# A change to a kernel

A Trainium2 kernel in raw Bass. Each change is traced through the code before it is run; then its result is given, and at the end why.

## The inputs

The reference program's inputs, by name, type and shape:

~~~text
r_dense_features: float32 [512, 128]
ids: int32 [512, 26]
tbl_0: float32 [12500, 128]
tbl_1: float32 [1250, 128]
tbl_2: float32 [125000, 128]
tbl_3: float32 [1250, 128]
tbl_4: float32 [12500, 128]
tbl_5: float32 [12500, 128]
tbl_6: float32 [1000, 128]
tbl_7: float32 [1250, 128]
tbl_8: float32 [1250, 128]
tbl_9: float32 [1250, 128]
tbl_10: float32 [12500, 128]
tbl_11: float32 [1250, 128]
tbl_12: float32 [1000, 128]
tbl_13: float32 [1000, 128]
tbl_14: float32 [1250, 128]
tbl_15: float32 [12500, 128]
tbl_16: float32 [1250, 128]
tbl_17: float32 [1000, 128]
tbl_18: float32 [12500, 128]
tbl_19: float32 [1250, 128]
tbl_20: float32 [1000, 128]
tbl_21: float32 [1250, 128]
tbl_22: float32 [1000, 128]
tbl_23: float32 [1250, 128]
tbl_24: float32 [1000, 128]
tbl_25: float32 [12500, 128]
W_top1: float32 [607, 512]
b_top1: float32 [512]
W_top2: float32 [512, 256]
b_top2: float32 [256]
W_top3: float32 [256, 1]
~~~

## The kernel

This version passes the check below.

~~~python
from contextlib import ExitStack
import concourse.bass as bass
from concourse import mybir
P = 128
ALU = mybir.AluOpType
ACT = mybir.ActivationFunctionType
F32 = mybir.dt.float32
F32R = mybir.dt.float32r
I32 = mybir.dt.int32
Q = 4
QP = P // Q
LINE = 4
SAMPLES = 4
SLOT = P
PARTS = 4
CHUNKS = 8
DVE_CHUNKS = (3, 6)
PICKED = (5, 7)
SPREAD = 4
RAW = 2
def dlrm_tower(nc, dense, ids, ids_by_table, tables, W1, b1, W2, b2, W3, out):
    B, D = dense.shape
    F = len(tables)
    N = F + 1
    H1 = W1.shape[1]
    H2 = W2.shape[1]
    TILES = B // P
    M1, M2 = H1 // P, H2 // P
    GROUPS = P // SAMPLES // PARTS
    HB = P // PARTS
    fit = [f for f in range(F) if tables[f].shape[0] <= CHUNKS * P and tables[f].shape[0] % CHUNKS == 0]
    A0, A = PICKED
    picked = fit[-A0:] + fit[-A:-A0]
    K = tables[picked[0]].shape[0] // CHUNKS
    assert all(tables[f].shape[0] == K * CHUNKS for f in picked)
    gathered_tables = [[f for f in range(F) if f not in picked[:n]] for n in PICKED]
    lines = []
    for t in range(TILES):
        features = [1 + f for f in gathered_tables[t * 2 // TILES]]
        first = LINE - 1 if t == 0 else LINE
        lines += [(t, features[:first])]
        lines += [(t, features[i:i + LINE]) for i in range(first, len(features), LINE)]
    assert TILES == LINE
    def line_of(t, f):
        return next(k for k, (tile, features) in enumerate(lines) if tile == t and f in features)
    def lines_of(tiles):
        return sum(t < tiles for t, _ in lines)
    HALF_TURN = N // 2
    FOLD_K = 3
    FOLD_I = N // FOLD_K
    FOLD = FOLD_I * HALF_TURN
    WIDE = N + HALF_TURN + Q
    assert D == P and N + Q <= QP and N % 2 == 1 and FOLD_I * FOLD_K == N and FOLD <= P
    assert W1.shape[0] == 2 * D + N * (N - 1) // 2
    def first_pair_row(j):
        return D + j * N - j * (j + 1) // 2
    def runs(features):
        found, i = [], 0
        while i < len(features):
            step = features[i + 1] - features[i] if i + 1 < len(features) else 1
            n = 1
            while i + n < len(features) and features[i + n] == features[i] + n * step:
                n += 1
            if n == 2 and step > 1 and i + 2 < len(features):
                n, step = 1, 1
            found.append((i, features[i], step, n))
            i += n
        return found
    wrapped = [(j, max(j + HALF_TURN + 1, FOLD_I * k), min(N, FOLD_I * (k + 1)) - max(j + HALF_TURN + 1, FOLD_I * k))
               for j in range(HALF_TURN) for k in range(FOLD_K) if FOLD_I * (k + 1) > j + HALF_TURN + 1]
    W_PAIR_LOADS = N - 1 + len(wrapped)
    HALF = B // 2
    picks = [(0, a) for a in range(A0)] + [(1, a) for a in range(A)]
    splits = {i: a for i, (h, a) in enumerate(picks) if h == 0 or a >= A0}
    EARLY = A0 + 2
    TURN_AFTER = (0, 1, 3, 4)
    def first_phase():
        line = 0
        for i in range(EARLY):
            yield "pick", i
            if i == 0:
                yield "turn_dense", 0
            if i in TURN_AFTER:
                yield "turn", line
                line += 1
        while line < lines_of(1):
            yield "turn", line
            line += 1
    def later_phases():
        line, pick = lines_of(1), EARLY
        for t in range(TILES):
            parts = [("interact", PARTS * t + i) for i in range(PARTS)]
            before = [("layer3", t - 1)] if t else []
            after = [("layer3", t)] if t == TILES - 1 else []
            first = ["pick"] if t == 0 else []
            spare = ["turn"] if sum(tile == t + 1 for tile, _ in lines) > 5 else []
            work = [parts[0], *before, *first, parts[1], "pick", *spare, parts[2], "pick", parts[3],
                    "turn", "turn", ("dense", t), "turn", ("fold", t), "turn",
                    ("layer1_low", t), ("layer1_high", t), "turn",
                    ("layer2_low", t), "turn", ("layer2_high", t), *after]
            for w in work:
                if w == "pick":
                    if pick < len(picks) and (t > 0 or pick not in splits):
                        yield "pick", pick
                        pick += 1
                elif w == "turn":
                    if line < min(lines_of(t + 2), len(lines)):
                        yield "turn", line
                        line += 1
                else:
                    yield w
            assert line == min(lines_of(t + 2), len(lines))
    order = [*first_phase(), *later_phases()]
    def before(what, work):
        return sum(w == what for w, _ in order[:order.index(work)])
    LAST_LINE = lines_of(1) - 1
    pick_copied_by = ["act" if i % 2 else "dve" for i in range(len(picks))]
    with ExitStack() as ctx:
        def sb(name, shape, dt=F32):
            return ctx.enter_context(nc.sbuf_tensor(name, shape, dt))
        def psum(name, shape):
            return ctx.enter_context(nc.psum_tensor(name, shape, F32))
        def sem(name):
            return ctx.enter_context(nc.semaphore(name))
        ids_sb = sb("ids_sb", [P, TILES, F], I32)
        ids_spread = sb("ids_spread", [P, SPREAD, HALF], I32)
        dense_sb = sb("dense_sb", [P, TILES, D])
        rows = sb("rows", [P, 2, F - A0, D])
        raw = sb("raw", [K, RAW, CHUNKS, D])
        high = sb("high", [K, A, CHUNKS, D], F32R)
        low = sb("low", [K, A, CHUNKS, D], F32R)
        onehot = sb("onehot", [K, 2, CHUNKS, HALF], F32R)
        row_of = sb("row_of", [K, CHUNKS])
        minus_row_of = sb("minus_row_of", [K, CHUNKS])
        turned = sb("turned", [P, TILES, P, QP])
        z = sb("z", [P, N + 1, WIDE])
        folded = sb("folded", [P, N, HALF_TURN])
        pairs = sb("pairs", [FOLD, FOLD_K, P])
        ident = sb("ident", [P, P])
        zero = sb("zero", [P, 1])
        w_pairs = sb("w_pairs", [FOLD, FOLD_K, H1])
        w_dense = sb("w_dense", [P, 2, H1])
        w2 = sb("w2", [P, M1, H2])
        w3 = sb("w3", [P, M2])
        bias1 = sb("bias1", [P, M1])
        bias2 = sb("bias2", [P, M2])
        h1 = sb("h1", [P, M1, P])
        h2 = sb("h2", [P, M2, P])
        y = sb("y", [1, B])
        ps_turn = [psum(f"ps_turn{i}", [P, LINE, P]) for i in range(2)]
        ps_pairs = psum("ps_pairs", [P, QP, QP])
        ps_mlp = [psum(f"ps_mlp{i}", [P, LINE, P]) for i in range(2)]
        ps_row_of = psum("ps_row_of", [P, LINE, P])[0:K, 0, 0:CHUNKS]
        ps_last_h1 = psum("ps_last_h1", [P, LINE, P])
        ps_h1 = [ps_mlp[0][:, 0, :], ps_mlp[0][:, 1, :], ps_mlp[1][:, 0, :], ps_last_h1[:, 0, :]]
        ps_fold = ps_pairs[0:FOLD, 0:FOLD_K * P // QP, :].rearrange("p (k g) j -> p k (g j)", k=FOLD_K)
        ps_picked = [ps[:, 0:HALF // P, :] for ps in ps_mlp]
        ids0_loaded = sem("ids0_loaded")
        ids_loaded = sem("ids_loaded")
        dense_loaded = sem("dense_loaded")
        ident_zeroed = sem("ident_zeroed")
        constants_ready = sem("constants_ready")
        zero_ready = sem("zero_ready")
        gathered = [sem(f"gathered_{k}") for k in range(len(lines))]
        raw_loaded = [sem(f"raw_loaded_{i}") for i in range(RAW)]
        w_pairs_loaded = sem("w_pairs_loaded")
        w_dense_loaded = sem("w_dense_loaded")
        w_dense_summed = sem("w_dense_summed")
        w2_loaded = sem("w2_loaded")
        small_loaded = sem("small_loaded")
        pads_zeroed = sem("pads_zeroed")
        ids_ready = [sem(f"ids_ready_{i}") for i in range(SPREAD)]
        high_ready = sem("high_ready")
        low_ready = sem("low_ready")
        row_of_copied = sem("row_of_copied")
        onehot_dve = sem("onehot_dve")
        distance_act = sem("distance_act")
        onehot_act = sem("onehot_act")
        picked_ps = sem("picked_ps")
        picked_act = sem("picked_act")
        picked_dve = sem("picked_dve")
        turned_ps = sem("turned_ps")
        turned_act = sem("turned_act")
        turned_dve = sem("turned_dve")
        pairs_ps = sem("pairs_ps")
        square_ready = sem("square_ready")
        z_ready = sem("z_ready")
        folded_act = sem("folded_act")
        fold_ps = sem("fold_ps")
        pairs_act = sem("pairs_act")
        h1_ps = sem("h1_ps")
        h1_act = sem("h1_act")
        h1_dve = sem("h1_dve")
        h2_ps = sem("h2_ps")
        h2_act = sem("h2_act")
        h2_dve = sem("h2_dve")
        y_ps = sem("y_ps")
        y_ready = sem("y_ready")
        y_stored = sem("y_stored")
        def wait_picks(eng, n):
            for who, copied in (("act", picked_act), ("dve", picked_dve)):
                if who in pick_copied_by[:n]:
                    eng.wait_ge(copied, pick_copied_by[:n].count(who))
        def wait_lines(eng, n):
            eng.wait_ge(turned_act, 1 + n - (n > LAST_LINE))
            if n > LAST_LINE:
                eng.wait_ge(turned_dve, 1)
        def line_bank(k):
            return ps_turn[(k + 1) % 2]
        def copy_turned(copy, k):
            t, features = lines[k]
            for i, f, step, n in runs(features):
                last = copy(turned[:, t, :, f:f + step * (n - 1) + 1:step],
                            line_bank(k)[:, i:i + n, :].rearrange("d n b -> d b n"))
            return last
        def copy_picked(copy, i):
            h, a = picks[i]
            f = 1 + picked[a]
            tiles = slice(h * HALF // P, (h + 1) * HALF // P)
            return copy(turned[:, tiles, :, f], ps_picked[i % 2])
        def diagonals():
            return bass.AP(z, 1, [[(N + 1) * WIDE, P], [WIDE + 1, N], [1, HALF_TURN]])
        block = ctx.enter_context(nc.Block())
        @block.sync
        def _(sp):
            def spread_ids(i):
                if i >= SPREAD:
                    sp.wait_ge(onehot_dve, 2 * (i - SPREAD + 1))
                    sp.wait_ge(distance_act, i - SPREAD + 1)
                h, a = picks[i]
                f = picked[a]
                sp.dma_start(ids_spread[:, i % SPREAD, :],
                             ids_by_table[f:f + 1, h * HALF:(h + 1) * HALF].to_broadcast([P, HALF]),
                             ).then_inc(ids_ready[i % SPREAD], 16)
            def load_raw(a):
                if a >= RAW:
                    sp.wait_ge(low_ready, a - RAW + 1)
                whole = K // 16 * 16
                table = tables[picked[a]].rearrange("(p c) d -> p c d", c=CHUNKS)
                for p0, p1 in ((0, whole), (whole, K)):
                    sp.dma_start(raw[p0:p1, a % RAW, :, :], table[p0:p1]).then_inc(raw_loaded[a % RAW], 16)
            sp.dma_start(ids_sb[:, 0, :], ids[0:P, :]).then_inc(ids0_loaded, 16)
            spread_ids(0)
            load_raw(0)
            sp.dma_start(ids_sb[:, 1:TILES, :],
                         ids[P:B, :].rearrange("(t p) f -> p t f", p=P)).then_inc(ids_loaded, 16)
            load_raw(1)
            spread_ids(1)
            sp.dma_start(dense_sb[:, :, :], dense.rearrange("(t p) d -> p t d", p=P)).then_inc(dense_loaded, 16)
            spread_ids(2)
            for a in range(RAW, A0):
                load_raw(a)
                spread_ids(a + 1)
            sp.dma_start(w_dense[:, 0, :], W1[0:D, :]).then_inc(w_dense_loaded, 16)
            sp.dma_start(w_dense[:, 1, :], W1[W1.shape[0] - D:W1.shape[0], :]).then_inc(w_dense_loaded, 16)
            sp.dma_start(w2[:, :, :], W2.rearrange("(k p) n -> p k n", p=P)).then_inc(w2_loaded, 16)
            for i in range(N):
                k, r = divmod(i, FOLD_I)
                n = min(HALF_TURN, N - 1 - i)
                if n > 0:
                    sp.dma_start(w_pairs[r * HALF_TURN:r * HALF_TURN + n, k, :],
                                 W1[first_pair_row(i):first_pair_row(i) + n, :]).then_inc(w_pairs_loaded, 16)
                if i % 4 == 0 and A0 + 1 + i // 4 < len(picks):
                    spread_ids(A0 + 1 + i // 4)
                    if A0 + i // 4 < A:
                        load_raw(A0 + i // 4)
            for j, i, n in wrapped:
                k, r = divmod(i, FOLD_I)
                p0 = r * HALF_TURN + N - 1 - (i - j)
                p1 = p0 + (HALF_TURN - 1) * (n - 1) + 1
                r0 = first_pair_row(j) + i - j - 1
                sp.dma_start(w_pairs[p0:p1:HALF_TURN - 1, k, :], W1[r0:r0 + n, :]).then_inc(w_pairs_loaded, 16)
            with nc.allow_non_contiguous_dma(reason="biases and the last weights, one value per partition"):
                sp.dma_start(bias1[:, :], b1.rearrange("(m p) -> p m", p=P)).then_inc(small_loaded, 16)
                sp.dma_start(bias2[:, :], b2.rearrange("(m p) -> p m", p=P)).then_inc(small_loaded, 16)
                sp.dma_start(w3[:, :], W3.rearrange("(m p) o -> p (m o)", p=P)).then_inc(small_loaded, 16)
            sp.wait_ge(y_ready, TILES)
            sp.dma_start(out.rearrange("b o -> o b"), y[:, :]).then_inc(y_stored, 16)
            sp.wait_ge(y_stored, 16)
        @block.gpsimd
        def _(pool):
            nc.gpsimd.memset(ident[:, :], 0.0).then_inc(ident_zeroed, 1)
            pool.wait_ge(ident_zeroed, 1)
            nc.gpsimd.affine_select(out=ident[:, :], in_=ident[:, :], compare_op=ALU.not_equal, fill=1.0,
                                    base=0, pattern=[[-1, P]], channel_multiplier=1).then_inc(constants_ready, 1)
            nc.gpsimd.iota(row_of[:, :], [[1, CHUNKS]], base=0, channel_multiplier=CHUNKS,
                           allow_small_or_imprecise_dtypes=True).then_inc(constants_ready, 1)
            nc.gpsimd.iota(minus_row_of[:, :], [[-1, CHUNKS]], base=0, channel_multiplier=-CHUNKS,
                           allow_small_or_imprecise_dtypes=True).then_inc(constants_ready, 1)
            for t in range(TILES):
                if t == 0:
                    pool.wait_ge(ids0_loaded, 16)
                if t == 1:
                    pool.wait_ge(ids_loaded, 16)
                if t >= 2:
                    pool.wait_ge(turned_ps, 1 + lines_of(t - 1))
                for i, f in enumerate(gathered_tables[t * 2 // TILES]):
                    pool.indirect_dma_start(
                        rows[:, t % 2, i, :], None, tables[f],
                        bass.IndirectOffsetOnAxis(ids_sb[:, t, f:f + 1], 0),
                    ).then_inc(gathered[line_of(t, 1 + f)], 16)
        @block.tensor
        def _(pe):
            def pick(i):
                h, a = picks[i]
                pe.wait_ge(high_ready, a + 1)
                pe.wait_ge(low_ready, a + 1)
                if n_layers := before("layer3", ("pick", i)):
                    pe.wait_ge(y_ready, n_layers)
                if i >= 2:
                    wait_picks(pe, i - 1)
                for c in range(CHUNKS):
                    if c == 0:
                        pe.wait_ge(onehot_dve, 2 * i + 1)
                    elif c == DVE_CHUNKS[0]:
                        pe.wait_ge(onehot_dve, 2 * i + 2)
                    elif c == DVE_CHUNKS[1]:
                        pe.wait_ge(onehot_act, i + 1)
                    for part in (high, low):
                        mm = pe.matmul(ps_picked[i % 2].rearrange("d t b -> d (t b)"), part[:, a, c, :],
                                       onehot[:, i % 2, c, :],
                                       start=(c == 0 and part is high), stop=(c == CHUNKS - 1 and part is low))
                mm.then_inc(picked_ps, 1)
            def turn_dense():
                pe.wait_ge(constants_ready, 1)
                pe.wait_ge(dense_loaded, 16)
                for t in range(TILES):
                    mm = pe.transpose(ps_turn[0][:, t, :], dense_sb[:, t, :], ident[:, :])
                mm.then_inc(turned_ps, 1)
            def turn(k):
                t, features = lines[k]
                pe.wait_ge(gathered[k], 16 * len(features))
                if k >= 1:
                    wait_lines(pe, k - 1)
                for i, f in enumerate(features):
                    mm = pe.transpose(line_bank(k)[:, i, :],
                                      rows[:, t % 2, gathered_tables[t * 2 // TILES].index(f - 1), :], ident[:, :])
                mm.then_inc(turned_ps, 1)
            def interact(u):
                t, part = divmod(u, PARTS)
                if part == 0:
                    if t == 0:
                        pe.wait_ge(pads_zeroed, 1)
                    if t % (TILES // 2) == 0:
                        wait_picks(pe, len(picks) if t else A0)
                    wait_lines(pe, lines_of(t + 1))
                    if t >= 1:
                        pe.wait_ge(pairs_act, t)
                for g in range(part * GROUPS, (part + 1) * GROUPS):
                    for s in range(SAMPLES):
                        one = turned[:, t, QP * s + g, :]
                        mm = pe.matmul(ps_pairs[QP * s:QP * (s + 1), g, 0:N], one, one[:, 0:N],
                                       start=True, stop=True)
                if part == PARTS - 1:
                    mm.then_inc(pairs_ps, 1)
            def layer1_dense(t):
                if t == 0:
                    pe.wait_ge(w_dense_summed, 1)
                else:
                    pe.wait_ge(y_ready, t)
                wait_picks(pe, before("pick", ("dense", t)))
                for m in range(M1):
                    pe.matmul(ps_h1[m], w_dense[:, 0, m * P:m * P + P], turned[:, t, :, 0],
                              start=(m != 1), stop=False, skip_group_check=True)
            def fold(t):
                pe.wait_ge(folded_act, t + 1)
                for k in range(FOLD_K):
                    part = folded[:, FOLD_I * k:FOLD_I * (k + 1), :].rearrange("b i d -> b (i d)")
                    mm = pe.transpose(ps_fold[:, k, :], part, ident[:, :])
                mm.then_inc(fold_ps, 1)
            def layer1_low(t):
                if t == 0:
                    pe.wait_ge(w_pairs_loaded, 16 * W_PAIR_LOADS)
                pe.wait_ge(pairs_act, t + 1)
                for m in range(0, M1 // 2):
                    layer1_pairs(m)
            def layer1_pairs(m):
                for k in range(FOLD_K):
                    mm = pe.matmul(ps_h1[m], w_pairs[:, k, m * P:m * P + P], pairs[:, k, :],
                                   start=False, stop=(k == FOLD_K - 1), skip_group_check=True)
                if m > 0:
                    mm.then_inc(h1_ps, 1)
            def layer2(t, m):
                if t == 0:
                    pe.wait_ge(w2_loaded, 16)
                pe.wait_ge(h1_act, 2 * t + 1)
                for k in range(M1):
                    if k == M1 - 2:
                        pe.wait_ge(h1_dve, t + 1)
                    if k == M1 - 1:
                        pe.wait_ge(h1_act, 2 * t + 2)
                    mm = pe.matmul(ps_mlp[m][:, 2, :], w2[:, k, m * P:m * P + P], h1[:, k, :],
                                   start=(k == 0), stop=(k == M1 - 1))
                mm.then_inc(h2_ps, 1)
            def layer3(t):
                if t == 0:
                    pe.wait_ge(small_loaded, 48)
                pe.wait_ge(h2_act, t + 1)
                for k in range(M2):
                    if k == 1:
                        pe.wait_ge(h2_dve, t + 1)
                    mm = pe.matmul(ps_mlp[0][0:1, 3, :], w3[:, k:k + 1], h2[:, k, :],
                                   start=(k == 0), stop=(k == M2 - 1))
                mm.then_inc(y_ps, 1)
            for what, n in order:
                if what == "turn_dense":
                    turn_dense()
                elif what == "pick":
                    pick(n)
                elif what == "turn":
                    turn(n)
                elif what == "interact":
                    interact(n)
                elif what == "dense":
                    layer1_dense(n)
                elif what == "fold":
                    fold(n)
                elif what == "layer1_low":
                    layer1_low(n)
                elif what == "layer1_high":
                    for m in range(M1 // 2, M1):
                        layer1_pairs(m)
                elif what == "layer2_low":
                    layer2(n, 0)
                elif what == "layer2_high":
                    layer2(n, 1)
                else:
                    layer3(n)
        @block.scalar
        def _(act):
            def copy(dst, src):
                return nc.scalar.activation(dst, src, ACT.Copy)
            def split_high(a):
                act.wait_ge(raw_loaded[a % RAW], 32 * (a // RAW + 1))
                copy(high[:, a, :, :], raw[:, a % RAW, :, :]).then_inc(high_ready, 1)
            def onehot_rest(i):
                act.wait_ge(ids_ready[i % SPREAD], 16 * (i // SPREAD + 1))
                if i >= 2:
                    act.wait_ge(picked_ps, i - 1)
                for c in range(DVE_CHUNKS[1], CHUNKS):
                    last = nc.scalar.activation(onehot[:, i % 2, c, :], ids_spread[0:K, i % SPREAD, :],
                                                ACT.Abs, bias=minus_row_of[:, c:c + 1])
                last.then_inc(distance_act, 1)
                act.wait_ge(distance_act, i + 1)
                part = onehot[:, i % 2, DVE_CHUNKS[1]:CHUNKS, :]
                nc.scalar.activation(part, part.bitcast(F32), ACT.Relu, bias=1.0, scale=-1.0).then_inc(onehot_act, 1)
            act.wait_ge(zero_ready, 1)
            pads = turned[:, :, :, N:QP].rearrange("d t b n -> d (t b) n")
            copy(pads, zero[:, :].unsqueeze(2).to_broadcast(list(pads.shape))).then_inc(pads_zeroed, 1)
            split_high(0)
            act.wait_ge(constants_ready, 3)
            onehot_rest(0)
            split_high(1)
            for what, n in order:
                if what == "turn_dense":
                    act.wait_ge(turned_ps, 1)
                    copy(turned[:, :, :, 0], ps_turn[0][:, :, :]).then_inc(turned_act, 1)
                elif what == "pick":
                    if n + 2 in splits and n + 2 < A0:
                        split_high(splits[n + 2])
                    if n + 1 < len(picks) and n + 1 != EARLY:
                        onehot_rest(n + 1)
                    if pick_copied_by[n] == "act":
                        act.wait_ge(picked_ps, n + 1)
                        copy_picked(copy, n).then_inc(picked_act, 1)
                elif what == "turn":
                    if n != LAST_LINE:
                        act.wait_ge(turned_ps, n + 2)
                        copy_turned(copy, n).then_inc(turned_act, 1)
                    if n == LAST_LINE - 1:
                        onehot_rest(EARLY)
                elif what == "fold":
                    act.wait_ge(z_ready, n + 1)
                    if n:
                        act.wait_ge(fold_ps, n)
                    copy(folded[:, :, :], diagonals()).then_inc(folded_act, 1)
                    act.wait_ge(fold_ps, n + 1)
                    copy(pairs[:, :, :], ps_fold).then_inc(pairs_act, 1)
                elif what == "layer1_low" and n == 0:
                    for a in range(A0, A):
                        split_high(a)
                elif what == "layer1_high":
                    if n == 0:
                        act.wait_ge(small_loaded, 48)
                    for ms, made in (((0, 1), 1), ((3,), 3)):
                        act.wait_ge(h1_ps, 3 * n + made)
                        for m in ms:
                            last = nc.scalar.activation(h1[:, m, :], ps_h1[m], ACT.Relu, bias=bias1[:, m:m + 1])
                        last.then_inc(h1_act, 1)
                elif what == "layer2_low":
                    act.wait_ge(h2_ps, M2 * n + 1)
                    nc.scalar.activation(h2[:, 0, :], ps_mlp[0][:, 2, :], ACT.Relu,
                                         bias=bias2[:, 0:1]).then_inc(h2_act, 1)
        @block.vector
        def _(dve):
            def copy(dst, src):
                return nc.vector.tensor_copy(dst, src)
            def split_low(a):
                dve.wait_ge(high_ready, a + 1)
                nc.vector.tensor_tensor(low[:, a, :, :], raw[:, a % RAW, :, :], high[:, a, :, :].bitcast(F32),
                                        ALU.subtract).then_inc(low_ready, 1)
            def onehot_first(i):
                dve.wait_ge(ids_ready[i % SPREAD], 16 * (i // SPREAD + 1))
                if i >= 2:
                    dve.wait_ge(picked_ps, i - 1)
                c0 = 0
                for c1 in DVE_CHUNKS:
                    n = [K, c1 - c0, HALF]
                    nc.vector.tensor_tensor(onehot[:, i % 2, c0:c1, :],
                                            ids_spread[0:K, i % SPREAD, :].unsqueeze(1).to_broadcast(n),
                                            ps_row_of[:, c0:c1].unsqueeze(2).to_broadcast(n),
                                            ALU.is_equal).then_inc(onehot_dve, 1)
                    c0 = c1
            nc.vector.memset(zero[:, :], 0.0).then_inc(zero_ready, 1)
            dve.wait_ge(constants_ready, 3)
            copy(ps_row_of, row_of[:, :]).then_inc(row_of_copied, 1)
            dve.wait_ge(row_of_copied, 1)
            onehot_first(0)
            split_low(0)
            for what, n in order:
                if what == "pick":
                    if n + 1 in splits and n + 1 < A0:
                        split_low(splits[n + 1])
                    if n + 1 < len(picks):
                        onehot_first(n + 1)
                    if pick_copied_by[n] == "dve":
                        dve.wait_ge(picked_ps, n + 1)
                        copy_picked(copy, n).then_inc(picked_dve, 1)
                elif what == "turn" and n == LAST_LINE:
                    dve.wait_ge(turned_ps, n + 2)
                    copy_turned(copy, n).then_inc(turned_dve, 1)
                    dve.wait_ge(w_dense_loaded, 32)
                    nc.vector.tensor_tensor(w_dense[:, 0, :], w_dense[:, 0, :], w_dense[:, 1, :],
                                            ALU.add).then_inc(w_dense_summed, 1)
                elif what == "interact" and n % PARTS == PARTS - 1:
                    t = n // PARTS
                    dve.wait_ge(pairs_ps, t + 1)
                    if t:
                        dve.wait_ge(folded_act, t)
                    nc.vector.transpose(z[:, 0:N, 0:QP], ps_pairs[:, :, 0:N].rearrange("p g j -> p j g"),
                                        ).then_inc(square_ready, 1)
                    dve.wait_ge(square_ready, t + 1)
                    again = bass.AP(z, (N - HALF_TURN) * WIDE + N, [[(N + 1) * WIDE, P], [WIDE, HALF_TURN], [1, QP]])
                    nc.vector.transpose(again, ps_pairs[:, :, N - HALF_TURN:N].rearrange("p g j -> p j g"),
                                        ).then_inc(z_ready, 1)
                elif what == "layer1_low" and n == 0:
                    for a in range(A0, A):
                        split_low(a)
                elif what == "layer1_high":
                    if n == 0:
                        dve.wait_ge(small_loaded, 48)
                    dve.wait_ge(h1_ps, 3 * n + 2)
                    nc.vector.tensor_scalar(h1[:, 2, :], ps_h1[2], bias1[:, 2:3], 0.0,
                                            ALU.add, ALU.max).then_inc(h1_dve, 1)
                elif what == "layer2_high":
                    dve.wait_ge(h2_ps, M2 * n + 2)
                    nc.vector.tensor_scalar(h2[:, 1, :], ps_mlp[1][:, 2, :], bias2[:, 1:2], 0.0,
                                            ALU.add, ALU.max).then_inc(h2_dve, 1)
                elif what == "layer3":
                    dve.wait_ge(y_ps, n + 1)
                    copy(y[:, n * P:n * P + P], ps_mlp[0][0:1, 3, :]).then_inc(y_ready, 1)
_TABLES = 26
_INS = (["r_dense_features", "ids"] + [f"tbl_{i}" for i in range(_TABLES)]
        + ["W_top1", "b_top1", "W_top2", "b_top2", "W_top3"])
def kernel(**inputs):
    import numpy as _np
    import concourse.bacc as _bacc
    from concourse import mybir as _mybir
    from concourse.bass_utils import run_bass_kernel_spmd as _run
    nc = _bacc.Bacc("TRN2", target_bir_lowering=False, num_devices=1)
    arrays, args = {}, {}
    for name in _INS:
        a = _np.ascontiguousarray(inputs[name])
        arrays[f"in_{name}_dram"] = a
        args[name] = nc.dram_tensor(f"in_{name}_dram", a.shape, _mybir.dt.from_np(a.dtype), kind="ExternalInput").ap()
    a = _np.ascontiguousarray(_np.asarray(inputs["ids"]).T)
    arrays["in_ids_by_table_dram"] = a
    args["ids_by_table"] = nc.dram_tensor("in_ids_by_table_dram", a.shape, _mybir.dt.from_np(a.dtype),
                                          kind="ExternalInput").ap()
    out = nc.dram_tensor("out_dram", (inputs["ids"].shape[0], 1), _mybir.dt.float32, kind="ExternalOutput").ap()
    dlrm_tower(nc, args["r_dense_features"], args["ids"], args["ids_by_table"], [args[f"tbl_{i}"] for i in range(_TABLES)],
               args["W_top1"], args["b_top1"], args["W_top2"], args["b_top2"], args["W_top3"], out)
    r = _run(nc, [arrays], core_ids=[0])
    return r.results[0]["out_dram"]
~~~

## The check

Each version is built for the chip and then run in the instruction-level simulator with its race detector on. The run must end, and the outputs must be finite and agree with the reference within bounds. A version can fail by a data race, a semaphore race, a deadlock, NaN or inf, wrong values, a read of memory that it has not written, or a refusal by the build. The simulator fills memory that was never written with NaN and refuses most reads of bytes that still belong to an earlier tile.

## Change 1, to the kernel above

~~~diff
--- before.py
+++ after.py
@@ -15,7 +15,7 @@
 PARTS = 4
 CHUNKS = 8
 DVE_CHUNKS = (3, 6)
-PICKED = (5, 7)
+PICKED = (7, 7)
 SPREAD = 4
 RAW = 2
 def dlrm_tower(nc, dense, ids, ids_by_table, tables, W1, b1, W2, b2, W3, out):
~~~

### Trace

1. The diff has one hunk: `PICKED = (5, 7)` becomes `(7, 7)`, so A0 goes 5→7 and A stays 7. It touches `picked`, `gathered_tables`, `lines`, `picks`, `splits`, `EARLY`, `LAST_LINE` and `order`. It also touches the middle size of `rows`, the number of picks, and the semaphores counted by picks or lines (among them `picked_ps`, `picked_act`, `picked_dve`, `onehot_dve`, `distance_act`, `onehot_act`, `ids_ready`, `turned_*`).

2. Constants, with F=26, N=27 and TILES=4 by its assert. `picked = fit[-A0:] + fit[-A:-A0]` is `fit[-7:]` plus an empty slice, the same set of seven tables as before, so the equal-K assert keeps its truth. Both entries of `gathered_tables` hold 19 tables. Tile 0 is split 3,4,4,4,4 and the others 4,4,4,4,3: 5 lines each, 20 in all. Formerly tiles 0 and 1 had 21 features and 6 lines each. `rows` shrinks from 21 to 19 rows per slot, and `high` and `low` are sized by A and unchanged. Space closes.

3. Picks: 7+7=14, `splits` is {0..6}, and `EARLY = A0 + 2` is 9. `LAST_LINE = lines_of(1) - 1` is 4 (formerly 5). `first_phase` with `TURN_AFTER = (0, 1, 3, 4)` gives: pick 0, dense, turn 0, pick 1, turn 1, pick 2, pick 3, turn 2, pick 4, turn 3, picks 5, 6, 7, 8, then turn 4.

4. Do the later phases emit everything? At t=0, picks 9, 10 and 11 come; `spare` is empty since tile 1 has 5 lines, and six "turn" entries cover 5 lines, so the assert holds. At t=1, picks 12 and 13 come. All 14 precede `interact` 8, which waits for `len(picks)`. Closed.

5. Does SP load every id row and table? It issues `spread_ids` 0, 1, 2, then for a=2..6 `load_raw(a)` and `spread_ids(a + 1)`, up to 7. In the weight loop `A0 + 1 + i // 4 < len(picks)` gives 8..13 at i=0,4,..,20. All 14 are covered, and raws 0..6 are covered. The later `range(A0, A)` splits are empty, and splits 0..6 are done before the loops or under `n + 2 < A0` and `n + 1 < A0`. Closed.

6. Line banks: `turn(k)` waits for `wait_lines(pe, k - 1)`, which covers line k-2, the former user of the bank. For k=6, n=5 exceeds LAST_LINE=4, so it needs `turned_act` 5 (dense plus lines 0..3) and `turned_dve` 1. This matches the copy of line 4 on the Vector queue. Closed.

7. When does ACT build the one-hot rest of each pick? At pick n it runs `onehot_rest(n + 1)` unless `n + 1 != EARLY` is false, so the call for 9 is skipped at pick 8. It is made instead at `if n == LAST_LINE - 1: onehot_rest(EARLY)`. Before the change that was line 4 with EARLY=7, after picks 0..6. Now it is line 3, and by step 3 line 3 stands between pick 4 and pick 5. Is call 9 there satisfiable?

8. ACT by hand: `onehot_rest(0)` runs before the loop; picks 0..4 run rests 1..5. At line 3, `distance_act` and `onehot_act` stand at 6. Now `onehot_rest(9)` waits `ids_ready[1]` ≥ 48, meaning spreads 1, 5 and 9. SP's `spread_ids(9)` needs `onehot_dve` ≥ 12 and `distance_act` ≥ 6; DVE reaches 12 with `onehot_first(5)` at pick 4, so this wait is met. The next is `act.wait_ge(picked_ps, i - 1)`, that is ≥ 8.

9. Who raises `picked_ps` to 8? Only `mm.then_inc(picked_ps, 1)` at the end of `pick(7)`. PE finishes pick 5, which needs `onehot_act` ≥ 6, and `picked_ps` becomes 6. `pick(6)` at c=6 executes `pe.wait_ge(onehot_act, i + 1)`, ≥ 7. That seventh increment comes from ACT's `onehot_rest(6)`, issued at its pick 5 step, behind the blocked wait in ACT's own program. Could pick 5 itself lack its copies? It waits for picks 0..3, all copied by ACT or DVE by then. So PE stops at 6, ACT waits for 8, and neither can move.

10. Does another engine break the cycle? `onehot_act` has only ACT as incrementer and `picked_ps` only PE. DVE soon stops at `picked_ps` as well, and SP stops at a later `spread_ids` needing `distance_act` 7. No way out. Does a race come before the stop? `spread_ids(9)` overwrites slot 1 only after both readers of pick 5 have counted, and the tail of `onehot[:, 1]` is not written by rest 9 because the wait holds it back. None found.

11. Weighing: the schedule, space and loads adapt to the constant, but the placement of `onehot_rest(EARLY)` relied on line LAST_LINE-1 following all early picks. The circular wait between ACT (`picked_ps` ≥ 8) and PE (`onehot_act` ≥ 7) is met on every schedule. The forecast is a deadlock.

Verdict before the run: it deadlocks (chance of passing: 2 in 100).

### Result

The version deadlocked.

~~~text
DeadlockException: Deadlock detected!
simulate(): machine quiescent with 17 timeline(s) still parked — deadlock:
  Core 0: ACT waits for PE, PE waits for ACT.
  Core 0: ACT is stuck at I-1628 (Activation, kernel.py:441): picked_ps (Sem144) is 6 and must be >= 8. PE I-586 (Matmult, kernel.py:320) would add 1, but comes 3 instructions after I-583, where PE is stuck; 7 more instructions would add to it.
  Core 0: PE is stuck at I-583 (Matmult, kernel.py:320): onehot_act (Sem143) is 6 and must be >= 7. ACT I-1631 (Activation, kernel.py:446) would add 1, but comes 2 i
~~~

## Trying a fix

Step 9 found it: ACT is stuck in `onehot_rest(9)`, `picked_ps` 6 against 8, and PE in `pick(6)`, `onehot_act` 6 against 7. `LAST_LINE - 1` precedes picks 5 to 8; only line `LAST_LINE` follows every early pick, so the call must move there.

~~~diff
--- before.py
+++ after.py
@@ -468,5 +468,5 @@
                         act.wait_ge(turned_ps, n + 2)
                         copy_turned(copy, n).then_inc(turned_act, 1)
-                    if n == LAST_LINE - 1:
+                    if n == LAST_LINE:
                         onehot_rest(EARLY)
                 elif what == "fold":
~~~

With the call at line 4, ACT has issued rests 0 to 8, so PE can finish picks 7 and 8, and `picked_ps` 8 arrives. Rest 9 still precedes rest 10 and `pick(9)`. Spread 13 then finds `distance_act` 10 without needing weights. Banks, row slots and the 14 pick counts close by recount. A fault hidden behind the deadlock, in the later phases, is the remaining risk and looks small. Chance of passing: 93 in 100.

The patched version passed the check.

The run confirms that the later phases hold with 14 picks; it was not on a chip. The patch cures the fault: in ACT's program rest 9 now comes after rest 8 and the copy of pick 7, so rests 6 to 8 no longer stand behind its wait. "only line `LAST_LINE` follows every early pick" is false, since lines 5 to 19 do too, though they come after pick 9, which needs rest 9, and so is "must move there": `TURN_AFTER` could instead put line 3 after pick 8, untested.

## Why change 1 failed

The code decides: an increment that stands behind a blocked wait in the same program cannot free that wait. In the first kernel `EARLY` was 7 and the call stood at line 4, after picks 0 to 6, so its wait for 6 could be met. A chip would hang too (not run): the Trainium skill's page on debugging hangs names unsatisfiable semaphore waits as a cause.

The trace in hindsight. Steps 7 to 9 decided it, and they hold. The message also bears out step 8, which held that `ids_ready[1]` ≥ 48 is met, since ACT is stuck on `picked_ps`, the wait after it. The race asked about in step 10 did not come before the stop. The patched version supports steps 2 to 6: the loads, line banks and schedule hold with seven picks per half. No step rested on left-out lines.

To carry over. When a constant changes how many items a hand-interleaved schedule holds, recompute where each specially placed call falls in every engine's program, and check that its wait can be met by work that does not need a later increment from that same program.
